# A change to a kernel

A Trainium2 kernel in raw Bass. Each change is traced through the code before it is run; then its result is given, and at the end why.

## The inputs

From the reference program:

~~~python
kernel_name = 'mk_adaln_d1_jaxref_r8_967b26'
~~~

The reference program's inputs, by name, type and shape:

~~~text
L0_attn_x: float32 [1, 2048, 128]
L0_attn_w_qkv: float32 [384, 128]
L0_attn_w_gated: float32 [128, 128]
L0_attn_w_proj: float32 [128, 128]
L0_attn_gn_weight: float32 [128]
L0_attn_gn_bias: float32 [128]
L0_ffn_weight_q: int8 [128, 128]
L0_ffn_weight_scale: float32 [128]
L0_ffn_bias: float32 [128]
L0_c: float32 [1, 128]
L0_wmod: float32 [128, 768]
~~~

## The kernel

This version passes the check below. Parts that the changes do not touch are left out, as marked.

~~~python
from contextlib import ExitStack
import numpy as np
import concourse.bass as bass
from concourse import mybir
F32 = mybir.dt.float32
BF16 = mybir.dt.bfloat16
I32 = mybir.dt.int32
ALU = mybir.AluOpType
ACT = mybir.ActivationFunctionType
AX = mybir.AxisListType
P = 128
T = 2048
C = 128
H, D = 16, 8
L = 32
NJ = P // L
NG = H // NJ
TILES = T // P
GT = 2
GROUPS = TILES // GT
GW = GT * P
NC = GW // L
EARLY = 4
BLOCKS = GT * NJ + 1
LN_EPS = 1e-5
Q_EPS = 1e-6
Q_MAX = 127.0
ROUND = 12582912.0
WIDTHS = dict(ident=P, rope=GT * 4 * C, carry=P, mask=L, kmask=L, jmask=NJ, until=NJ, heads=P)
# ... lines 30 to 33 left out
CONSTS = _n
def constants():
# ... lines 36 to 42 left out
    def frame(fn, sign):
        return fn(t[:, None] * freq[None, :])[:, None, :] * growth[None] ** (sign * t[:, None, None])
    def table(first, second):
        return np.stack([first, second], axis=2).reshape(GT, P, C)
    cq, sq, ck, sk = frame(np.cos, 1.0), frame(np.sin, 1.0), frame(np.cos, -1.0), frame(np.sin, -1.0)
    scale = D ** -0.5
    rope = np.concatenate([scale * table(cq, cq), table(ck, ck), scale * table(-sq, sq), table(-sk, sk)], axis=2)
    carry = np.zeros((H, 2, D // 2, H, 2, D // 2))
    for h in range(H):
# ... lines 52 to 57 left out
    c = {
        "ident": np.eye(P),
        "rope": rope.transpose(1, 0, 2).reshape(P, GT * 4 * C),
        "carry": carry.reshape(P, P),
        "mask": np.arange(L)[None, :] >= (p % L)[:, None],
# ... lines 63 to 68 left out
def build(nc, x, wqkvg, wproj, gn, wq8, frow, wmod, consts, out):
    with ExitStack() as ctx:
        def sb(name, shape, dt=F32):
            return ctx.enter_context(nc.sbuf_tensor(name, shape, dt))
        def sem(name):
            return ctx.enter_context(nc.semaphore(name))
        X = sb("X", [P, TILES, C])
        K = sb("K", [P, CONSTS])
# ... lines 77 to 102 left out
        wpart = sb("wpart", [C, 3, C], BF16)
        st1 = sb("st1", [P, TILES, 9])
        mv1 = sb("mv1", [P, TILES, 2])
        rs1 = sb("rs1", [P, TILES])
        XN = sb("XN", [P, 2, GT, C])
        HTR = sb("HTR", [C, GT, NJ, NJ, L])
        HT = sb("HT", [C, GROUPS, GW])
        SG = sb("SG", [C, T])
        T1 = sb("T1", [P, 2, 2 * C])
        T2 = sb("T2", [P, 2, 2 * C])
        QK = sb("QK", [P, 2, GT, 2 * C])
        QG = sb("QG", [C, 2, NG, GW])
        KX = sb("KX", [C, 2, NC, NJ, L])
        VX = sb("VX", [P, 3, NJ, GT * NG, NJ, D])
        VB = sb("VB", [P, 2, NJ, GT, C])
        AM = sb("AM", [P, 3, NJ * P])
        SC = sb("SC", [C, 2, BLOCKS, L])
        PV = sb("PV", [C, 2, BLOCKS, L])
        Y = sb("Y", [C, T])
        SGY = sb("SGY", [C, T])
# ... lines 123 to 129 left out
        WA = sb("WA", [C, C])
        WB = sb("WB", [C, C])
# ... lines 132 to 134 left out
        XB = sb("XB", [P, GROUPS, GT, C])
        st2 = sb("st2", [P, TILES, 9])
        mv2 = sb("mv2", [P, TILES, 2])
        rs2 = sb("rs2", [P, TILES])
        nb2 = sb("nb2", [P, TILES])
        Z = sb("Z", [P, 2, GT, C])
        ZC = sb("ZC", [P, 2, GT, C])
        H2 = sb("H2", [P, 3, GT, C])
        am = sb("am", [P, TILES])
        xs = sb("xs", [P, TILES])
        rx = sb("rx", [P, TILES])
        U = sb("U", [P, 2, GT, C])
        rbias = sb("rbias", [P, 2])
        XQ = sb("XQ", [C, 2, GW], BF16)
        OUT = sb("OUT", [P, GROUPS, GT, C])
        def bank(name):
            return ctx.enter_context(nc.psum_tensor(name, [P, 512], F32))
# ... lines 152 to 166 left out
        rope_loaded = [sem("rope_loaded0"), sem("rope_loaded1")]
        ht_tile, ht_first, v_first, qg_first = sem("ht_tile"), sem("ht_first"), sem("v_first"), sem("qg_first")
        st1_ready, vb_zeroed, qg1_zeroed = sem("st1_ready"), sem("vb_zeroed"), sem("qg1_zeroed")
        consts_loaded = sem("consts_loaded")
# ... lines 171 to 182 left out
        xn_ready, ht_psum, ht_ready = sem("xn_ready"), sem("ht_psum"), sem("ht_ready")
        qkv_psum, v_psum = sem("qkv_psum"), sem("v_psum")
        g_psum, g_ready = sem("g_psum"), sem("g_ready")
        rope_parts, qk_ready, vb_ready = sem("rope_parts"), sem("qk_ready"), sem("vb_ready")
        kt_psum, kx_ready = sem("kt_psum"), sem("kx_ready")
        qg_ready = sem("qg_ready")
        v_stored = [sem("v_stored0"), sem("v_stored1")]
        htr_ready, vx_first, vx_psum = sem("htr_ready"), sem("vx_first"), sem("vx_psum")
        vx_loaded = [sem(f"vx_loaded{b}") for b in range(3)]
        warm_zeroed = sem("warm_zeroed")
        states_zeroed = sem("states_zeroed")
        kv_psum, states_ready = sem("kv_psum"), sem("states_ready")
        prefix_ready, pv_zeroed = sem("prefix_ready"), sem("pv_zeroed")
        a_psum, a_ready, y_partial = sem("a_psum"), sem("a_ready"), sem("y_partial")
        y_psum, y_ready, gn_stats = sem("y_psum"), sem("y_ready"), sem("gn_stats")
        gn_step, gn_psum, gn_ve, gn_rstd = sem("gn_step"), sem("gn_psum"), sem("gn_ve"), sem("gn_rstd")
        gate_ready, prep_step = sem("gate_ready"), sem("prep_step")
# ... lines 200 to 211 left out
        values = nc.dram_tensor("values", (GROUPS, L, NJ * GW), F32, kind="Internal").ap()
# ... lines 213 to 216 left out
        def _(sp):
            def load_x(g, n):
                t = slice(GT * g, GT * (g + n))
                sp.dma_start(X[:, t, :], x_tiles[:, t, :]).then_inc(x_loaded[g], 16)
# ... lines 221 to 232 left out
            sp.dma_start(Frow[:].rearrange("p a c -> p (a c)"), frow.partition_broadcast(P)).then_inc(out_weights_loaded, 16)
            def store_v(g):
                b = g % 2
                sp.wait_ge(vb_ready, GT * g)
                sp.dma_start(values[g].rearrange("s (m x) -> m s x", m=NJ), VB[:, b, NJ - 1].rearrange("p i c -> p (i c)"))\
                    .then_inc(v_stored[b], 16)
            def load_v(g):
# ... lines 240 to 248 left out
                for j in range(NJ):
                    sp.dma_start(VX[L * j:L * j + L, b, :, :, j, :].rearrange("p m n e -> p (m n) e"), parts[j])\
                        .then_inc(vx_loaded[b], 16)
            store_v(1)
            for g in range(1, GROUPS):
                load_v(g)
# ... lines 255 to 264 left out
        def _(pool):
# ... lines 266 to 271 left out
            def ln1_root(g):
                t = slice(GT * g, GT * g + GT)
                pool.wait_ge(ln1_mv, GT * (g + 1))
                pool.tensor_tensor(rs1[:, t], mv1[:, t, 1], expo[:], ALU.pow).then_inc(ln1_rstd, 1)
            def center(g):
                pool.wait_ge(ln1_rstd, g + 1)
                if g == 2:
                    pool.wait_ge(ht_tile, GT)
                else:
                    pool.wait_ge(ht_psum, g - 2)
                for i in range(GT):
                    n = GT * g + i
                    pool.tensor_scalar(XN[:, g % 2, i, :], X[:, n, :], mv1[:, n, 0:1], rs1[:, n:n + 1],
                                       ALU.subtract, ALU.mult).then_inc(xn_ready, 1)
            def repeat_first(i):
                pool.wait_ge(ht_first, i + 1)
                tokens = HT[:, 0, P * i:P * i + P].rearrange("p (m t) -> p m t", m=NJ)
                pool.tensor_copy(HTR[:, i], tokens[:, :, None, :].to_broadcast([C, NJ, NJ, L])).then_inc(htr_ready, 1)
            def ln2_root(g):
                t = slice(GT * g, GT * g + GT)
                pool.wait_ge(ln2_mv, GT * (g + 1))
                pool.tensor_tensor(rs2[:, t], mv2[:, t, 1], expo[:], ALU.pow).then_inc(ln2_rstd, 1)
            def add_rotations(g, i):
                n = GT * g + i
                pool.wait_ge(rope_parts, 2 * (n + 1))
                if g >= 2:
                    pool.wait_ge(kv_psum, g - 1)
                pool.tensor_tensor(QK[:, g % 2, i, :], T1[:, n % 2, :], T2[:, n % 2, :], ALU.add).then_inc(qk_ready, 1)
            def gate_y(g):
                pool.wait_ge(y_ready, g + 1)
                pool.wait_ge(g_ready, g + 1)
                t = slice(GW * g, GW * g + GW)
                pool.tensor_tensor(SGY[:, t], Y[:, t], SG[:, t], ALU.mult).then_inc(gated_y, 1)
            def gated_weights():
                pool.wait_ge(gate_ready, 2)
                pool.tensor_tensor(gscale[:], Frow[:, 0, :], gate[:, 1, :], ALU.mult).then_inc(prep_step, 1)
                pool.tensor_tensor(WpG[:], Wp[:], gate[:, 0, :], ALU.mult).then_inc(prep_step, 1)
                pool.tensor_tensor(gbias[:], Frow[:, 1, :], gate[:, 1, :], ALU.mult).then_inc(gates_ready, 1)
                pool.wait_ge(prep_step, 1)
                pool.tensor_tensor(wf[:], wf0[:], gscale[:], ALU.mult).then_inc(prep_step, 1)
            def normed_weights():
                pool.wait_ge(prep_step, 2)
                pool.tensor_scalar(WpW[:], WpG[:], Gn[:, 0:1], None, ALU.mult).then_inc(gates_ready, 1)
                pool.tensor_scalar(WpB[:], WpG[:], Gn[:, 1:2], None, ALU.mult).then_inc(gates_ready, 1)
            def split_weights(k):
                part, rest, after = [(0, wf, wf1), (1, wf1, wf2), (2, wf2, None)][k]
                pool.wait_ge(prep_step, 3 + 2 * k)
                ins = pool.tensor_copy(wpart[:, part, :], rest[:])
                if after is None:
                    ins.then_inc(gates_ready, 1)
                else:
                    ins.then_inc(prep_step, 1)
                    pool.wait_ge(prep_step, 4 + 2 * k)
                    pool.tensor_tensor(after[:], rest[:], wpart[:, part, :], ALU.subtract).then_inc(prep_step, 1)
            pool.memset(QG[:, 0], 0.0).then_inc(qg_zeroed, 1)
            pool.memset(st2[:, :, 6:8], 0.0)
            pool.memset(st2[:, :, 8:9], C * LN_EPS)
            pool.memset(gst[:, 6 * GROUPS:6 * GROUPS + 2], 0.0)
            pool.memset(gst[:, 6 * GROUPS + 2:6 * GROUPS + 3], T * LN_EPS).then_inc(eps_ready, 1)
            ln1_root(0)
            ln1_root(1)
            repeat_first(0)
            add_rotations(0, 0)
            repeat_first(1)
            ln1_root(2)
            center(2)
            add_rotations(1, 0)
            add_rotations(1, 1)
            ln1_root(3)
            for g in range(GROUPS):
                if g + 3 < GROUPS:
                    center(g + 3)
                if g + 2 < GROUPS:
                    add_rotations(g + 2, 0)
                    add_rotations(g + 2, 1)
                if 1 <= g <= EARLY:
                    gate_y(g - 1)
                if g + 4 < GROUPS:
                    ln1_root(g + 4)
                if g == 3:
                    gated_weights()
                if g == 4:
                    normed_weights()
                if g in (5, 6, 7):
                    split_weights(g - 5)
            pool.wait_ge(gn_ve, 1)
            pool.tensor_tensor(grs[:], gve[:], expo[:, 0:1], ALU.pow).then_inc(gn_rstd, 1)
            def add_bias(g):
                pool.wait_ge(x2_ready, g + 1)
                pool.tensor_tensor(XB[:, g], X2[:, g], gbias[:, None, :].to_broadcast([P, GT, C]),
                                   ALU.add).then_inc(xb_ready, 1)
            def add_shift(g):
                pool.wait_ge(zc_ready, g + 1)
                if g >= 3:
                    pool.wait_ge(u_ready, GT * (g - 2))
                pool.tensor_tensor(H2[:, g % 3], ZC[:, g % 2], mrow[:, 1:2, :].to_broadcast([P, GT, C]), ALU.add)\
                    .then_inc(h2_ready, 1)
            pool.wait_ge(wb_ready, 1)
            for g in range(EARLY + 2, GROUPS):
                gate_y(g)
            ln2_root(0)
            ln2_root(1)
            ln2_root(2)
            for g in range(2, GROUPS - 1):
                add_shift(g - 2)
                add_bias(g - 2)
                ln2_root(g + 1)
            add_shift(GROUPS - 3)
            add_shift(GROUPS - 2)
            add_bias(GROUPS - 3)
            add_shift(GROUPS - 1)
            add_bias(GROUPS - 2)
            add_bias(GROUPS - 1)
        @block.scalar
        def _(act):
            act.dma_start(CWmod[:, 0:1 + 2 * C], wmod[:, 0:1 + 2 * C]).then_inc(mod_loaded, 16)
# ... lines 388 to 391 left out
            def norm_first(i):
                act.wait_ge(mcol_ready, 2)
                act.wait_ge(ht_tile, i + 1)
                act.activation(HT[:, 0, P * i:P * i + P], pF0[i][:, 0:P], ACT.Identity, bias=mcol[:, 0:1], scale=mcol[:, 1:2])\
                    .then_inc(ht_first, 1)
            def prefix_first():
                act.wait_ge(v_psum, GT)
                act.wait_ge(vb_zeroed, 1)
                for k in (NJ - 1, 0, 1, 2):
                    rows = slice(0, L * (k + 1))
                    act.copy(VB[rows, 0, k].rearrange("p i c -> p (i c)"), pA[1][rows, 0:GW]).then_inc(v_first, 1)
            def keep_rows():
                act.wait_ge(mod_psum, 2)
                act.copy(mrow[:], pA[0][:].rearrange("p (a c) -> p a c", a=4)).then_inc(mrow_ready, 1)
            def spread_v(i):
                act.wait_ge(vx_zeroed, 1)
                act.wait_ge(vx_psum, i + 1)
                for j in range(NJ):
                    rows = slice(L * j, L * j + L)
                    act.copy(VX[rows, 0, :, NG * i:NG * i + NG, j, :],
                             pV0[i][rows, :].rearrange("p (m n k e) -> p m n k e", m=NJ, n=NG, k=NJ)[:, :, :, j, :])\
                        .then_inc(vx_first, 1)
            def norm_in(g):
                act.wait_ge(ht_psum, g)
                act.activation(HT[:, g, :], pH[:, 0:GW], ACT.Identity, bias=mcol[:, 0:1], scale=mcol[:, 1:2])\
                    .then_inc(ht_ready, 1)
            def gate_in(g):
                act.wait_ge(g_psum, g + 1)
                act.activation(SG[:, GW * g:GW * g + GW], pH[:, GW:2 * GW], ACT.Silu).then_inc(g_ready, 1)
            def late_gates_in(k):
                act.wait_ge(g_psum, EARLY + 2 * (k + 1))
                t = GW * (EARLY + 2 * k)
                act.activation(SG[:, t:t + 2 * GW], pQ[k][:], ACT.Silu).then_inc(g_ready, 2)
            def spread_k(g):
                act.wait_ge(consts_loaded, 16)
                act.wait_ge(kt_psum, g + 1)
                if g >= 2:
                    act.wait_ge(a_psum, GT * (g - 1))
                for j in range(NJ):
                    act.activation(KX[:, g % 2, :, j, :], pK[:, GW:2 * GW].rearrange("p (n t) -> p n t", t=L), ACT.Copy,
                                   scale=const["jmask"][:, j:j + 1])\
                        .then_inc(kx_ready, 1)
            def spread_q(g):
                b = g % 2
                act.wait_ge(kt_psum, g + 1)
                if g == 1:
                    act.wait_ge(qg1_zeroed, 1)
                if g >= 2:
                    act.wait_ge(y_psum, g - 1)
                for q in range(NG):
                    rows = slice(L * q, L * q + L)
                    act.copy(QG[rows, b, q, :], pK[rows, 0:GW]).then_inc(qg_ready, 1)
            def keep_y(g):
                act.wait_ge(y_psum, g + 1)
                if g == GROUPS - 1:
                    act.wait_ge(gn_stats, GROUPS)
                act.copy(Y[:, GW * g:GW * g + GW], pY[:, 0:GW]).then_inc(y_ready, 1)
            def store_v(g):
                b = g % 2
                act.wait_ge(vb_ready, GT * g)
                act.dma_start(values[g].rearrange("s (m x) -> m s x", m=NJ), VB[:, b, NJ - 1].rearrange("p i c -> p (i c)"))\
                    .then_inc(v_stored[b], 16)
            norm_first(0)
            norm_first(1)
            norm_in(1)
            prefix_first()
            spread_k(0)
            keep_rows()
            spread_v(0)
            spread_v(1)
            for g in range(GROUPS):
                if g >= 1:
                    keep_y(g - 1)
                    if g + 1 < GROUPS:
                        store_v(g + 1)
                if g == 0:
                    norm_in(2)
                if g + 1 < GROUPS:
                    spread_q(g + 1)
                    spread_k(g + 1)
                if g + 3 < GROUPS:
                    norm_in(g + 3)
                if g < EARLY:
                    gate_in(g)
            keep_y(GROUPS - 1)
            def keep_x2(g):
                act.wait_ge(ln2_stats, GT * (g + 1))
                act.copy(X2[:, g], pP[g % 4][:, 0:GW].rearrange("p (i c) -> p i c", i=GT)).then_inc(x2_ready, 1)
            def normed_x(g):
                act.wait_ge(x2_ready, g + 1)
                act.wait_ge(nb2_ready, g + 1)
                if g >= 2:
                    act.wait_ge(zc_ready, g - 1)
                for i in range(GT):
                    n = GT * g + i
                    act.activation(Z[:, g % 2, i, :], X2[:, g, i, :], ACT.Identity, bias=nb2[:, n:n + 1],
                                   scale=rs2[:, n:n + 1]).then_inc(z_ready, 1)
            def quantize(g):
                b = g % 2
                act.wait_ge(rx_ready, g + 1)
                if g >= 2:
                    act.wait_ge(u_psum, g - 1)
                for i in range(GT):
                    n = GT * g + i
                    act.activation(U[:, b, i, :], H2[:, g % 3, i, :], ACT.Identity, bias=rbias[:, 0:1],
                                   scale=rx[:, n:n + 1]).then_inc(u_ready, 1)
            def unbias_tile(i):
                act.wait_ge(u_psum, GROUPS - 1 + i + 1)
                act.activation(XQ[:, (GROUPS - 1) % 2, P * i:P * i + P], pT[i][:, 0:P], ACT.Identity,
                               bias=rbias[:, 1:2]).then_inc(xq_ready, 1)
            def unbias(g):
                b = g % 2
                act.wait_ge(u_psum, g + 1)
                if g >= 2:
                    act.wait_ge(ffn_psum, g - 1)
                act.activation(XQ[:, b, :], pU[b][:, 0:GW], ACT.Identity, bias=rbias[:, 1:2]).then_inc(xq_ready, 1)
# ... lines 508 to 533 left out
        def _(dve):
            def ln1(g):
                dve.wait_ge(x_loaded[g], 16)
                dve.wait_ge(st1_ready, 1)
                for i in range(GT):
                    n = GT * g + i
                    dve.bn_stats(st1[:, n, 0:6], X[:, n, :]).then_inc(ln1_stats, 1)
                for i in range(GT):
                    n = GT * g + i
                    dve.wait_ge(ln1_stats, n + 1)
                    dve.bn_aggr(mv1[:, n, :], st1[:, n, :]).then_inc(ln1_mv, 1)
            def ln1_apply(g):
                dve.wait_ge(ln1_rstd, g + 1)
                for i in range(GT):
                    n = GT * g + i
                    dve.tensor_scalar(XN[:, g % 2, i, :], X[:, n, :], mv1[:, n, 0:1], rs1[:, n:n + 1],
                                      ALU.subtract, ALU.mult).then_inc(xn_first, 1)
            def rope(g, i):
                dve.wait_ge(rope_loaded[i], 16)
                n = GT * g + i
                ps = pQ[n % 2]
                dve.wait_ge(qkv_psum, n + 1)
                if n >= 2:
                    dve.wait_ge(qk_ready, n - 1)
                dve.tensor_tensor(T1[:, n % 2, :], ps[:, 0:2 * C], const["rope"][:, 4 * C * i:4 * C * i + 2 * C], ALU.mult).then_inc(rope_parts, 1)
                by_half = lambda u: u.rearrange("p (h r i) -> p h r i", r=2, i=D // 2)
                dve.tensor_tensor(by_half(T2[:, n % 2, :]), by_half(ps[:, 0:2 * C])[:, :, ::-1, :],
                                  by_half(const["rope"][:, 4 * C * i + 2 * C:4 * C * i + 4 * C]), ALU.mult).then_inc(rope_parts, 1)
            def prefix_v(g, i):
                b, n = g % 2, GT * g + i
                dve.wait_ge(consts_loaded, 16)
                if i == 0 and g >= 2:
                    dve.wait_ge(kv_psum, g - 1)
                    if g >= 3:
                        dve.wait_ge(v_stored[b], 16 * ((g - 1) // 2))
                dve.tensor_tensor(VB[:, b, :, i, :], pQ[n % 2][:, None, 2 * C:3 * C].to_broadcast([P, NJ, C]),
                                  const["until"][:, :, None].to_broadcast([P, NJ, C]), ALU.mult).then_inc(vb_ready, 1)
            def prefixes(g):
                dve.wait_ge(kv_psum, g + 1)
                if g >= 2:
                    dve.wait_ge(states_ready, GT * (g - 1))
                dve.tensor_tensor(PV[:, g % 2, 1:BLOCKS, :], pR[:, 0:GW].rearrange("p (k e) -> p k e", e=L),
                                  const["kmask"][:, None, :].to_broadcast([C, GT * NJ, L]), ALU.mult).then_inc(prefix_ready, 1)
            def states(g, i):
                b = g % 2
                if i == 0:
                    dve.wait_ge(prefix_ready, g + 1)
                    if g < 2:
                        dve.wait_ge(pv_zeroed, 1)
                    if g >= 2:
                        dve.wait_ge(y_psum, g - 1)
                    dve.tensor_tensor(SC[:, b, 0:NJ + 1, :], pR[:, None, GW:GW + L].to_broadcast([C, NJ + 1, L]),
                                      PV[:, b, 0:NJ + 1, :], ALU.add).then_inc(states_ready, 1)
                else:
                    dve.wait_ge(states_ready, GT * g + 1)
                    dve.tensor_tensor(SC[:, b, NJ + 1:BLOCKS, :], SC[:, b, NJ:NJ + 1, :].to_broadcast([C, NJ, L]),
                                      PV[:, b, NJ + 1:BLOCKS, :], ALU.add).then_inc(states_ready, 1)
            def mask_scores(n):
                dve.wait_ge(a_psum, n + 1)
                if n >= 3:
                    dve.wait_ge(y_partial, n - 2)
                dve.tensor_tensor(AM[:, n % 3, :].rearrange("p (m t) -> p m t", t=L),
                                  pA[n % 2][:].rearrange("p (m t) -> p m t", t=L),
                                  const["mask"][:, None, :].to_broadcast([P, NJ * NG, L]), ALU.mult)\
                    .then_inc(a_ready, 1)
            def group_stats(g):
                dve.wait_ge(y_ready, g + 1)
                dve.bn_stats(gst[:, 6 * g:6 * g + 6], Y[:, GW * g:GW * g + GW]).then_inc(gn_stats, 1)
            def gates(k):
                raw = mrow[:, ::3, :]
                if k == 0:
                    dve.wait_ge(mrow_ready, 1)
                    dve.scalar_tensor_tensor(gate_abs[:], raw, -1.0, raw, ALU.mult, ALU.max).then_inc(mod_step, 1)
                    dve.tensor_scalar(gate_sgn[:], raw, 0.0, 2.0, ALU.is_ge, ALU.mult).then_inc(mod_step, 1)
                elif k == 1:
                    dve.tensor_scalar(cb1[:], mrow[:, 2, :], 1.0, None, ALU.add)
                    dve.wait_ge(mod_step, 2)
                    dve.tensor_scalar(gate_big[:], gate_abs[:], 0.25, None, ALU.max).then_inc(mod_step, 1)
                else:
                    dve.wait_ge(mod_step, 3)
                    dve.scalar_tensor_tensor(gate[:], gate_sgn[:], -1.0, gate_big[:], ALU.add, ALU.mult)\
                        .then_inc(gate_ready, 1)
                    dve.wait_ge(out_weights_loaded, 16 * 4)
                    dve.tensor_copy(wf0[:], W8[:]).then_inc(gate_ready, 1)
            dve.memset(warm[:], 0.0).then_inc(warm_zeroed, 1)
            dve.memset(SC[:, 1, BLOCKS - 1, :], 0.0).then_inc(states_zeroed, 1)
            dve.memset(PV[:, :, 0, :], 0.0).then_inc(pv_zeroed, 1)
            dve.memset(QG[:, 1], 0.0).then_inc(qg1_zeroed, 1)
            dve.memset(VB[:, 0, 0:NJ - 1], 0.0).then_inc(vb_zeroed, 1)
            ln1(0)
            ln1(1)
            dve.wait_ge(mod_psum, 1)
            dve.tensor_copy(mcol[:, 0:1], pA[0][:, 0:1]).then_inc(mcol_ready, 1)
            dve.tensor_scalar(mcol[:, 1:2], pA[0][:, 1:2], 1.0, None, ALU.add).then_inc(mcol_ready, 1)
            ln1_apply(0)
            ln1_apply(1)
            dve.memset(VX[:, 2], 0.0).then_inc(vx2_zeroed, 1)
            def add_second():
                dve.wait_ge(rope_parts, 2 * GT)
                dve.wait_ge(qk_ready, 1)
                dve.tensor_tensor(QK[:, 0, 1, :], T1[:, 1, :], T2[:, 1, :], ALU.add).then_inc(qk_ready, 1)
            def spread_first():
                dve.wait_ge(kt_psum, 1)
                dve.wait_ge(qg_zeroed, 1)
                for q in range(NG):
                    rows = slice(L * q, L * q + L)
                    dve.tensor_copy(QG[rows, 0, q, :], pH[rows, GW:2 * GW]).then_inc(qg_first, 1)
            rope(0, 0)
            rope(0, 1)
            add_second()
            ln1(2)
            spread_first()
            rope(1, 0)
            rope(1, 1)
            prefix_v(1, 0)
            prefix_v(1, 1)
            for g in range(GROUPS):
                prefixes(g)
                states(g, 0)
                states(g, 1)
                mask_scores(GT * g)
                if g >= 1 and g + 2 < GROUPS:
                    rope(g + 2, 0)
                mask_scores(GT * g + 1)
                if g == 0:
                    ln1(3)
                    rope(2, 0)
                if g + 2 < GROUPS:
                    prefix_v(g + 2, 0)
                    rope(g + 2, 1)
                    prefix_v(g + 2, 1)
                if g >= 1:
                    group_stats(g - 1)
                if g + 4 < GROUPS:
                    ln1(g + 4)
                if g < 3:
                    gates(g)
            dve.wait_ge(y_psum, GROUPS)
            dve.bn_stats(gst[:, 6 * (GROUPS - 1):6 * GROUPS], pY[:, 0:GW]).then_inc(gn_stats, 1)
            dve.wait_ge(eps_ready, 1)
            dve.wait_ge(gn_stats, GROUPS)
            dve.bn_aggr(gmv[:, 0:2], gst[:]).then_inc(gn_step, 1)
            dve.wait_ge(gn_step, 1)
            dve.tensor_scalar(gmv[:, 2:3], gmv[:, 0:1], -1.0, None, ALU.mult).then_inc(gn_step, 1)
            dve.scalar_tensor_tensor(gmv[:, 1:2], gmv[:, 0:1], gmv[:, 0:1], gmv[:, 1:2], ALU.mult, ALU.add)\
                .then_inc(gn_step, 1)
            dve.wait_ge(gn_psum, 1)
            dve.tensor_copy(ghead[:], pR[:, 0:3]).then_inc(gn_step, 1)
            dve.tensor_tensor(nmw[:], pR[:, 2:3], Gn[:, 0:1], ALU.mult).then_inc(gn_step, 1)
            dve.wait_ge(gn_step, 4)
            dve.scalar_tensor_tensor(gve[:], ghead[:, 0:1], ghead[:, 2:3], ghead[:, 1:2], ALU.mult, ALU.add)\
                .then_inc(gn_ve, 1)
            dve.wait_ge(gn_step, 5)
            dve.wait_ge(gates_ready, 3)
            dve.tensor_scalar(WpN[:], WpG[:], nmw[:], None, ALU.mult).then_inc(gn_step, 1)
            dve.wait_ge(gn_step, 6)
            dve.wait_ge(gn_rstd, 1)
            dve.scalar_tensor_tensor(WB[:], WpN[:], grs[:], WpB[:], ALU.mult, ALU.add).then_inc(wb_ready, 1)
            def gate_y(g):
                dve.wait_ge(y_ready, g + 1)
                dve.wait_ge(g_ready, EARLY + 2)
                t = slice(GW * g, GW * g + GW)
                dve.tensor_tensor(SGY[:, t], Y[:, t], SG[:, t], ALU.mult).then_inc(gated_late, 1)
            for g in range(EARLY, EARLY + 2):
                gate_y(g)
            def shift(g):
                t = slice(GT * g, GT * g + GT)
                dve.wait_ge(ln2_rstd, g + 1)
                dve.scalar_tensor_tensor(nb2[:, t], mv2[:, t, 0], -1.0, rs2[:, t], ALU.mult, ALU.mult)\
                    .then_inc(nb2_ready, 1)
            def ln2(g):
                dve.wait_ge(proj_psum, g + 1)
                for i in range(GT):
                    dve.bn_stats(st2[:, GT * g + i, 0:6], pP[g % 4][:, P * i:P * i + P]).then_inc(ln2_stats, 1)
                for i in range(GT):
                    n = GT * g + i
                    dve.wait_ge(ln2_stats, n + 1)
                    dve.bn_aggr(mv2[:, n, :], st2[:, n, :]).then_inc(ln2_mv, 1)
            def modulate(g):
                dve.wait_ge(z_ready, GT * (g + 1))
                if g >= 2:
                    dve.wait_ge(h2_ready, g - 1)
                dve.tensor_tensor(ZC[:, g % 2], Z[:, g % 2], cb1[:, None, :].to_broadcast([P, GT, C]), ALU.mult)\
                    .then_inc(zc_ready, 1)
            def finish(g, i):
                b, n = g % 2, GT * g + i
                dve.wait_ge(ffn_psum, g + 1)
                dve.wait_ge(xb_ready, g + 1)
                dve.scalar_tensor_tensor(OUT[:, g, i, :], pF[b][:, P * i:P * i + P], xs[:, n:n + 1],
                                         XB[:, g, i, :], ALU.mult, ALU.add).then_inc(out_ready, 1)
            def absmax(g):
                t = slice(GT * g, GT * g + GT)
                dve.wait_ge(h2_ready, g + 1)
                dve.tensor_reduce(am[:, t], H2[:, g % 3], AX.X, ALU.max, apply_absolute_value=True)\
                    .then_inc(amax_ready, 1)
            def scale(g):
                t = slice(GT * g, GT * g + GT)
                dve.wait_ge(amax_ready, g + 1)
                dve.tensor_scalar(xs[:, t], am[:, t], Q_EPS, 1.0 / Q_MAX, ALU.max, ALU.mult).then_inc(xs_ready, 1)
            def inverse(g):
                t = slice(GT * g, GT * g + GT)
                dve.wait_ge(xs_ready, g + 1)
                dve.reciprocal(rx[:, t], xs[:, t]).then_inc(rx_ready, 1)
# ... lines 737 to 779 left out
        def _(pe):
            ident = const["ident"]
            def keep_warm(n, at=pA[0]):
                for _ in range(n):
                    pe.matmul(at[:, 0:P], warm[:], warm[:], start=True, stop=True)
            pe.wait_ge(warm_zeroed, 1)
            keep_warm(9)
            pe.wait_ge(mod_loaded, 16)
            pe.wait_ge(silu_ready, 1)
            pe.matmul(pA[0][:, 0:1], Wmod[:, 0:C], silu_c[:], start=True, stop=True)
            pe.matmul(pA[0][:, 1:2], Wmod[:, C:2 * C], silu_c[:], start=True, stop=True).then_inc(mod_psum, 1)
            def transpose_x(g):
                pe.wait_ge(ident_loaded, 16)
                if g == 1:
                    pe.wait_ge(xn_first, GT * 2)
                    pe.wait_ge(ht_first, 1)
                else:
                    pe.wait_ge(xn_ready, GT * (g - 1))
                    pe.wait_ge(ht_ready, g - 1)
                if g >= 4:
                    pe.wait_ge(g_ready, min(g - 3, EARLY))
                for i in range(GT):
                    ins = pe.transpose(pH[:, P * i:P * i + P], XN[:, g % 2, i, :], ident)
                ins.then_inc(ht_psum, 1)
            def project_qkv(g, i):
                n = GT * g + i
                pe.wait_ge(ht_ready, g)
                if g == 1:
                    pe.wait_ge(rope_parts, 2 * (n - 1))
                else:
                    pe.wait_ge(vb_ready, n - 1 - GT)
                tokens = HT[:, g, P * i:P * i + P]
                pe.matmul(pQ[n % 2][:, 0:3 * C], tokens, Wqkv[:], start=True, stop=True).then_inc(qkv_psum, 1)
            def project_gate(g):
                pe.wait_ge(ht_ready, min(g + 2, GROUPS - 1))
                if g >= 1:
                    pe.wait_ge(g_ready, g)
                pe.matmul(pH[:, GW:2 * GW], Wg[:], HT[:, g, :], start=True, stop=True).then_inc(g_psum, 1)
            def late_gate(g):
                k, half = (g - EARLY) // 2, (g - EARLY) % 2
                pe.wait_ge(vb_ready, TILES - GT)
                pe.matmul(pQ[k][:, GW * half:GW * half + GW], Wg[:], HT[:, g, :], start=True, stop=True)\
                    .then_inc(g_psum, 1)
            def transpose_qk(g):
                b = g % 2
                pe.wait_ge(kx_ready, NJ * g)
                if g >= 2:
                    pe.wait_ge(qg_ready, NG * (g - 1))
                for i in range(GT):
                    pe.wait_ge(qk_ready, GT * g + i + 1)
                    ins = pe.transpose(pK[:, P * i:P * i + P], QK[:, b, i, 0:C], ident)
                for i in range(GT):
                    ins = pe.transpose(pK[:, GW + P * i:GW + P * i + P], QK[:, b, i, C:2 * C], ident)
                ins.then_inc(kt_psum, 1)
            def add_prefixes(g):
                b = g % 2
                if g == 0:
                    pe.wait_ge(v_first, NJ)
                else:
                    pe.wait_ge(vb_ready, GT * g)
                    pe.wait_ge(states_ready, GT * g)
                for i in range(GT):
                    for q in range(NG):
                        ch = slice(L * q, L * q + L)
                        pe.matmul(pR[ch, P * i:P * i + P], QK[:, b, i, C + L * q:C + L * q + L], VB[:, b, :, i, ch],
                                  start=True, stop=True, skip_group_check=True)
            def carry_state(g):
                if g == 0:
                    pe.wait_ge(states_zeroed, 1)
                pe.matmul(pR[:, GW:GW + L], const["carry"], SC[:, (g - 1) % 2, BLOCKS - 1, :],
                          start=True, stop=True, skip_group_check=True).then_inc(kv_psum, 1)
            def scores(g, i):
                b, n = g % 2, GT * g + i
                if n == 0:
                    pe.wait_ge(mrow_ready, 1)
                elif n == 1:
                    pe.wait_ge(v_first, NJ)
                else:
                    pe.wait_ge(a_ready, n - 1)
                for m in range(NJ):
                    t = slice(P * i + L * m, P * i + L * m + L)
                    ins = pe.matmul(pA[n % 2][:, P * m:P * m + P],
                                    KX[:, b, NJ * i + m, :, :].rearrange("p j s -> p (j s)"), QG[:, b, :, t],
                                    start=True, stop=True)
                ins.then_inc(a_psum, 1)
            def times_v(g, i):
                n = GT * g + i
                pe.wait_ge(a_ready, n + 1)
                for m in range(NJ):
                    k = NJ * i + m
                    for q in range(NG):
                        ins = pe.matmul(pY[L * q:L * q + L, L * k:L * k + L],
                                        VX[:, g % 3, m, NG * i + q].rearrange("p j e -> p (j e)"),
                                        AM[:, n % 3, P * m + L * q:P * m + L * q + L],
                                        start=(k == 0), stop=False, skip_group_check=True)
                ins.then_inc(y_partial, 1)
            def times_states(g, i):
                b = g % 2
                pe.wait_ge(states_ready, GT * g + i + 1)
                for m in range(NJ):
                    k = NJ * i + m
                    for q in range(NG):
                        ins = pe.matmul(pY[L * q:L * q + L, L * k:L * k + L], SC[:, b, NJ * i + m, :],
                                        QG[:, b, q, L * k:L * k + L], start=False, stop=True, skip_group_check=True)
                if i == GT - 1:
                    ins.then_inc(y_psum, 1)
            def transpose_first(i):
                pe.wait_ge(ident_loaded, 16)
                pe.wait_ge(xn_first, i + 1)
                pe.transpose(pF0[i][:, 0:P], XN[:, 0, i, :], ident).then_inc(ht_tile, 1)
            def project_first(i):
                pe.wait_ge(weights_loaded, 16)
                pe.wait_ge(ht_first, i + 1)
                tokens = HT[:, 0, P * i:P * i + P]
                pe.matmul(pQ[i][:, 0:2 * C], tokens, Wqkv[:, 0:2 * C], start=True, stop=True).then_inc(qkv_psum, 1)
                pe.matmul(pA[1][:, P * i:P * i + P], tokens, Wqkv[:, 2 * C:3 * C], start=True, stop=True).then_inc(v_psum, 1)
            def transpose_qk_first(i):
                pe.wait_ge(qk_ready, i + 1)
                pe.wait_ge(ht_ready, 1)
                pe.transpose(pH[:, GW + P * i:GW + P * i + P], QK[:, 0, i, 0:C], ident)
                ins = pe.transpose(pK[:, GW + P * i:GW + P * i + P], QK[:, 0, i, C:2 * C], ident)
                if i == GT - 1:
                    ins.then_inc(kt_psum, 1)
            def values_first(i):
                pe.wait_ge(htr_ready, i + 1)
                if i == 1:
                    pe.wait_ge(qg_first, NG)
                for m in range(NJ):
                    ins = pe.matmul(pV0[i][:, P * m:P * m + P], HTR[:, i, m].rearrange("p j t -> p (j t)"), Wqkv[:, 2 * C:3 * C],
                                    start=True, stop=True)
                ins.then_inc(vx_psum, 1)
            keep_warm(2, pR)
            transpose_first(0)
            transpose_first(1)
            keep_warm(1, pR)
            project_first(0)
            project_first(1)
            transpose_x(1)
            pe.wait_ge(mod_rows_loaded, 16)
            pe.matmul(pA[0][:], silu_c[:].to_broadcast([C, P]), Wmod[:, 2 * C:6 * C], start=True, stop=True).then_inc(mod_psum, 1)
            transpose_qk_first(0)
            transpose_qk_first(1)
            values_first(0)
            project_qkv(1, 0)
            project_qkv(1, 1)
            pe.wait_ge(consts_loaded, 16)
            add_prefixes(0)
            carry_state(0)
            for g in range(GROUPS):
                b = g % 2
                if g == 0:
                    pe.wait_ge(qg_first, NG)
                else:
                    pe.wait_ge(qg_ready, NG * g)
                pe.wait_ge(kx_ready, NJ * (g + 1))
                scores(g, 0)
                if g == 0:
                    values_first(1)
                    scores(g, 1)
                    transpose_qk(g + 1)
                    pe.wait_ge(vx_first, GT * NJ)
                    transpose_x(2)
                else:
                    if g + 1 < GROUPS:
                        transpose_qk(g + 1)
                    if g + 2 < GROUPS:
                        project_qkv(g + 2, 0)
                    scores(g, 1)
                if g >= 1:
                    pe.wait_ge(y_ready, g)
                if g >= 1:
                    pe.wait_ge(vx_loaded[g % 3], 16 * NJ * ((g + 2) // 3))
                times_v(g, 0)
                times_states(g, 0)
                if g == 0:
                    project_qkv(g + 2, 0)
                if g + 2 < GROUPS:
                    project_qkv(g + 2, 1)
                if g < EARLY:
                    project_gate(g)
                if g + 3 < GROUPS and g >= 1:
                    transpose_x(g + 3)
                times_v(g, 1)
                times_states(g, 1)
                if g == 0:
                    transpose_x(3)
                if g + 1 < GROUPS:
                    add_prefixes(g + 1)
                    carry_state(g + 1)
            def residual(g):
                b = g % 4
                if g == 2:
                    pe.wait_ge(y_ready, GROUPS)
                if g == 3:
                    pe.wait_ge(ht_ready, GROUPS - 1)
                if g >= 4:
                    pe.wait_ge(x2_ready, g - 3)
                pe.matmul(pP[b][:, 0:GW], ident, X[:, GT * g:GT * g + GT, :].rearrange("p i c -> p (i c)"),
                          start=True, stop=False, skip_group_check=True)
            def project_out(g):
                b = g % 4
                if g < EARLY:
                    pe.wait_ge(gated_y, g + 1)
                elif g < EARLY + 2:
                    pe.wait_ge(gated_late, g - EARLY + 1)
                else:
                    pe.wait_ge(gated_y, g - 1)
                for i in range(GT):
                    t = slice(GW * g + P * i, GW * g + P * i + P)
                    dst = pP[b][:, P * i:P * i + P]
                    pe.matmul(dst, SG[:, t], WB[:], start=False, stop=False, skip_group_check=True)
                    ins = pe.matmul(dst, SGY[:, t], WA[:], start=False, stop=True, skip_group_check=True)
                ins.then_inc(proj_psum, 1)
            def transpose_u(g):
                b = g % 2
                pe.wait_ge(u_ready, GT * (g + 1))
                if g >= 2:
                    pe.wait_ge(xq_ready, g - 1)
                for i in range(GT):
                    ins = pe.transpose(pU[b][:, P * i:P * i + P], U[:, b, i, :], ident)
                ins.then_inc(u_psum, 1)
            def feed_forward(g):
                b = g % 2
                pe.wait_ge(xq_ready, g + 1)
                if g >= 2:
                    pe.wait_ge(out_ready, GT * (g - 1))
                for i in range(GT):
                    for w in range(3):
                        ins = pe.matmul(pF[b][:, P * i:P * i + P], XQ[:, b, P * i:P * i + P], wpart[:, w, :],
                                        start=(w == 0), stop=(w == 2))
                ins.then_inc(ffn_psum, 1)
            late_gate(EARLY)
            late_gate(EARLY + 1)
            residual(3)
            pe.wait_ge(gn_step, 3)
            pe.matmul(pR[:, 0:3], const["heads"], gmv[:], start=True, stop=True).then_inc(gn_psum, 1)
            late_gate(EARLY + 2)
            late_gate(EARLY + 3)
            residual(0)
            residual(1)
# ... lines 1020 to 1037 left out
            def transpose_tile(i):
                pe.wait_ge(u_ready, GT * (GROUPS - 1) + i + 1)
                pe.wait_ge(x2_ready, GROUPS)
                pe.transpose(pT[i][:, 0:P], U[:, (GROUPS - 1) % 2, i, :], ident).then_inc(u_psum, 1)
            def feed_forward_tile(i):
                pe.wait_ge(xq_ready, GROUPS - 1 + i + 1)
                for w in range(3):
                    ins = pe.matmul(pL[i][:, 0:P], XQ[:, (GROUPS - 1) % 2, P * i:P * i + P], wpart[:, w, :],
                                    start=(w == 0), stop=(w == 2))
                ins.then_inc(ffn_psum, 1)
# ... lines 1048 to 1052 left out
def kernel(**inputs):
# ... lines 1054 to 1070 left out
    args = [nc.dram_tensor(k, v.shape, mybir.dt.from_np(v.dtype), kind="ExternalInput").ap() for k, v in arrays.items()]
    out = nc.dram_tensor("out", (T, C), F32, kind="ExternalOutput").ap()
# ... lines 1073 to 1076 left out
~~~

## The check

Each version is built for the chip and then run in the instruction-level simulator with its race detector on. The run must end, and the outputs must be finite and agree with the reference within bounds. A version can fail by a data race, a semaphore race, a deadlock, NaN or inf, wrong values, a read of memory that it has not written, or a refusal by the build. The simulator fills memory that was never written with NaN and refuses most reads of bytes that still belong to an earlier tile.

## Change 1, to the kernel above

~~~diff
--- before.py
+++ after.py
@@ -348,12 +348,11 @@
                     gate_y(g - 1)
                 if g + 4 < GROUPS:
                     ln1_root(g + 4)
-                if g == 3:
+                if g == 6:
                     gated_weights()
-                if g == 4:
                     normed_weights()
-                if g in (5, 6, 7):
-                    split_weights(g - 5)
+            for k in range(3):
+                split_weights(k)
             pool.wait_ge(gn_ve, 1)
             pool.tensor_tensor(grs[:], gve[:], expo[:, 0:1], ALU.pow).then_inc(gn_rstd, 1)
             def add_bias(g):
@@ -462,17 +461,22 @@
             for g in range(GROUPS):
                 if g >= 1:
                     keep_y(g - 1)
-                    if g + 1 < GROUPS:
+                    if g + 1 < GROUPS - 1:
                         store_v(g + 1)
                 if g == 0:
                     norm_in(2)
                 if g + 1 < GROUPS:
                     spread_q(g + 1)
+                if 1 <= g < EARLY:
+                    gate_in(g)
+                if g + 1 < GROUPS:
                     spread_k(g + 1)
                 if g + 3 < GROUPS:
                     norm_in(g + 3)
-                if g < EARLY:
-                    gate_in(g)
+                if g == 0:
+                    gate_in(0)
+                if g + 2 == GROUPS - 1:
+                    store_v(GROUPS - 1)
             keep_y(GROUPS - 1)
             def keep_x2(g):
                 act.wait_ge(ln2_stats, GT * (g + 1))
@@ -648,26 +652,41 @@
             prefix_v(1, 0)
             prefix_v(1, 1)
             for g in range(GROUPS):
+                n = GT * g
                 prefixes(g)
                 states(g, 0)
-                states(g, 1)
-                mask_scores(GT * g)
-                if g >= 1 and g + 2 < GROUPS:
-                    rope(g + 2, 0)
-                mask_scores(GT * g + 1)
                 if g == 0:
+                    states(g, 1)
+                    mask_scores(n)
+                    mask_scores(n + 1)
                     ln1(3)
                     rope(2, 0)
-                if g + 2 < GROUPS:
-                    prefix_v(g + 2, 0)
-                    rope(g + 2, 1)
-                    prefix_v(g + 2, 1)
-                if g >= 1:
-                    group_stats(g - 1)
+                    prefix_v(2, 0)
+                    rope(2, 1)
+                    prefix_v(2, 1)
+                    ln1(4)
+                    continue
+                mask_scores(n)
+                states(g, 1)
+                group_stats(g - 1)
                 if g + 4 < GROUPS:
                     ln1(g + 4)
-                if g < 3:
-                    gates(g)
+                if g + 2 < GROUPS - 1:
+                    prefix_v(g + 2, 0)
+                    rope(g + 2, 0)
+                    mask_scores(n + 1)
+                    prefix_v(g + 2, 1)
+                    rope(g + 2, 1)
+                elif g + 2 < GROUPS:
+                    prefix_v(g + 2, 0)
+                    prefix_v(g + 2, 1)
+                    rope(g + 2, 0)
+                    mask_scores(n + 1)
+                    rope(g + 2, 1)
+                else:
+                    mask_scores(n + 1)
+                if 4 <= g < 7:
+                    gates(g - 4)
             dve.wait_ge(y_psum, GROUPS)
             dve.bn_stats(gst[:, 6 * (GROUPS - 1):6 * GROUPS], pY[:, 0:GW]).then_inc(gn_stats, 1)
             dve.wait_ge(eps_ready, 1)
@@ -808,6 +827,7 @@
                     pe.wait_ge(rope_parts, 2 * (n - 1))
                 else:
                     pe.wait_ge(vb_ready, n - 1 - GT)
+                    pe.wait_ge(rope_parts, 2 * (n - 1))
                 tokens = HT[:, g, P * i:P * i + P]
                 pe.matmul(pQ[n % 2][:, 0:3 * C], tokens, Wqkv[:], start=True, stop=True).then_inc(qkv_psum, 1)
             def project_gate(g):
@@ -818,6 +838,7 @@
             def late_gate(g):
                 k, half = (g - EARLY) // 2, (g - EARLY) % 2
                 pe.wait_ge(vb_ready, TILES - GT)
+                pe.wait_ge(rope_parts, 2 * TILES)
                 pe.matmul(pQ[k][:, GW * half:GW * half + GW], Wg[:], HT[:, g, :], start=True, stop=True)\
                     .then_inc(g_psum, 1)
             def transpose_qk(g):
@@ -925,44 +946,55 @@
             pe.wait_ge(consts_loaded, 16)
             add_prefixes(0)
             carry_state(0)
-            for g in range(GROUPS):
-                b = g % 2
-                if g == 0:
-                    pe.wait_ge(qg_first, NG)
-                else:
-                    pe.wait_ge(qg_ready, NG * g)
+            def values_here(g):
+                pe.wait_ge(y_ready, g)
+                pe.wait_ge(vx_loaded[g % 3], 16 * NJ * ((g + 2) // 3))
+            pe.wait_ge(qg_first, NG)
+            pe.wait_ge(kx_ready, NJ)
+            scores(0, 0)
+            values_first(1)
+            scores(0, 1)
+            transpose_qk(1)
+            pe.wait_ge(vx_first, GT * NJ)
+            transpose_x(2)
+            times_v(0, 0)
+            times_states(0, 0)
+            project_qkv(2, 0)
+            project_qkv(2, 1)
+            project_gate(0)
+            times_v(0, 1)
+            times_states(0, 1)
+            transpose_x(3)
+            add_prefixes(1)
+            carry_state(1)
+            for g in range(1, GROUPS):
+                pe.wait_ge(qg_ready, NG * g)
                 pe.wait_ge(kx_ready, NJ * (g + 1))
                 scores(g, 0)
-                if g == 0:
-                    values_first(1)
+                if g + 1 < GROUPS:
+                    transpose_qk(g + 1)
+                if g + 2 < GROUPS - 1:
+                    if g < EARLY:
+                        project_gate(g)
+                    values_here(g)
+                    times_v(g, 0)
+                    times_states(g, 0)
+                    project_qkv(g + 2, 0)
                     scores(g, 1)
-                    transpose_qk(g + 1)
-                    pe.wait_ge(vx_first, GT * NJ)
-                    transpose_x(2)
+                    project_qkv(g + 2, 1)
+                    if g < EARLY:
+                        pe.wait_ge(g_ready, g + 1)
+                    transpose_x(g + 3)
                 else:
-                    if g + 1 < GROUPS:
-                        transpose_qk(g + 1)
                     if g + 2 < GROUPS:
                         project_qkv(g + 2, 0)
+                        project_qkv(g + 2, 1)
                     scores(g, 1)
-                if g >= 1:
-                    pe.wait_ge(y_ready, g)
-                if g >= 1:
-                    pe.wait_ge(vx_loaded[g % 3], 16 * NJ * ((g + 2) // 3))
-                times_v(g, 0)
-                times_states(g, 0)
-                if g == 0:
-                    project_qkv(g + 2, 0)
-                if g + 2 < GROUPS:
-                    project_qkv(g + 2, 1)
-                if g < EARLY:
-                    project_gate(g)
-                if g + 3 < GROUPS and g >= 1:
-                    transpose_x(g + 3)
+                    values_here(g)
+                    times_v(g, 0)
+                    times_states(g, 0)
                 times_v(g, 1)
                 times_states(g, 1)
-                if g == 0:
-                    transpose_x(3)
                 if g + 1 < GROUPS:
                     add_prefixes(g + 1)
                     carry_state(g + 1)
~~~

### Trace

1. The hunks in order.
 - Pool: `gated_weights` and `normed_weights` move to g == 6 and the three `split_weights` go after the loop (`prep_step`, `gates_ready`, WpG, wf, wpart).
 - ACT: `gate_in(g)` for g = 1..3 moves between `spread_q` and `spread_k`; `store_v(7)` moves from g = 6 to the end of g = 5 (VB, `v_stored`, pH, SG).
 - DVE: the main loop is reordered. `states(g, 1)` follows the first mask, `prefix_v(g + 2, i)` comes before `rope(g + 2, i)` for g >= 1, and `gates` moves to g = 4..6 (pQ, VB, T1, T2, SC, mrow).
 - PE `project_qkv` and `late_gate`: a `rope_parts` wait is added (pQ).
 - PE main loop: g = 0 is written out, and for g = 1..4 the order is gate (only for g < EARLY), values, qkv, scores, qkv, transpose, with a different order for g = 5..7 (pH, pY, pQ, pA).

2. Pool weights. Does a moved count break? `prep_step` goes gscale 1, WpG 2, wf 3; `split_weights(0)` waits for 3, copies to 4, waits for 4, subtracts to 5; k = 1 gives 6 and 7; k = 2 waits for 7 and increments `gates_ready`. `gates_ready` is 1 from gbias, 3 after `normed_weights`, 4 at the end. `gated_weights` needs `gate_ready` 2, which DVE `gates(2)` gives at g = 6. Pool has already issued `add_rotations(7, 1)` at g = 5, so DVE is not waiting for anything behind this wait. DVE asks for `gates_ready` 3 only after its loop. This closes on the printed lines; the consumers of WA and wpart are partly left out.

3. ACT `store_v(7)`. It waits for `vb_ready` 14 before `keep_y(5)`. Can that block its own producer? DVE g = 5 issues `prefix_v(7, 0)` and `prefix_v(7, 1)` after `group_stats(4)`, which needs `y_ready` 5. `keep_y(4)` stands at the start of ACT g = 5, so it is already past. `prefix_v(7, 0)` waits for `kv_psum` 6 (`carry_state(5)`, at the end of PE g = 4) and `v_stored[1]` 48 (stores 1, 3, 5). All of these come earlier, so no cycle appears.

4. ACT gates against PE. At g = 1, PE issues `transpose_qk(2)` and then `project_gate(1)`, which waits for `ht_ready` 3 (`norm_in(3)`, ACT g = 0) and `g_ready` 1. ACT does `spread_q(2)` after `kt_psum` 3 and `y_psum` 1, then `gate_in(1)` on `g_psum` 2. PE's `pe.wait_ge(g_ready, g + 1)` before `transpose_x(4)` is met by that `gate_in(1)`, and it keeps the transpose into pH away from ACT's Silu read of the same bank. `project_gate(1)` follows the `ht_ready` 3 wait, so the last `norm_in` read of pH is over. Closed.

5. DVE `states(g, 1)` after `mask_scores(n)`. At g = 1, `mask_scores(2)` needs `a_psum` 3, from `scores(1, 0)`, which needs `a_ready` 1 and no `states_ready`. PE `times_states(1, 0)` needs `states_ready` 3, given by `states(1, 0)`. No cycle.

6. pQ reuse, the write side. `project_qkv(3, 0)` has n = 6 and writes pQ[0]. It waits for `vb_ready` 3, meaning `prefix_v(2, 0)` has read tile 4, and now for `rope_parts` 10, meaning both rope products of tile 4 are done. For n = 15 the values are 12 and 28. `late_gate` asks for 14 and 32. These waits cover the swapped order against overwriting.

7. pQ reuse, the read side. Which wait makes `prefix_v` see the new tile? Its read is `pQ[n % 2][:, None, 2 * C:3 * C]`. Its waits are `consts_loaded` and, for i == 0, `kv_psum` g - 1 and `v_stored`. None is on `qkv_psum`. That wait exists on DVE only in `rope`: `dve.wait_ge(qkv_psum, n + 1)`. Before the change every `prefix_v(g, i)` followed its own `rope(g, i)` on the queue and inherited the wait. At new g = 0 the order `rope(2, 0)`, `prefix_v(2, 0)` still holds. At g = 1 the order is `prefix_v(3, 0)`, `rope(3, 0)`.

8. Could another wait order `prefix_v(3, 0)` after `project_qkv(3, 0)`? What DVE has seen by then:
 - `kv_psum` 2: `carry_state(1)`, before the PE g = 1 trip.
 - `a_psum` 3: `scores(1, 0)`, the first matmuls of that trip.
 - `y_ready` 1: `keep_y(0)`.
 - `x_loaded[5]` and the `ln1` waits: no PE work.
 - `v_stored[1]` 16: `store_v(1)`.
 PE reaches `project_qkv(3, 0)` only after `transpose_qk(2)`, `project_gate(1)`, `times_v(1, 0)` and `times_states(1, 0)`. Nothing DVE waited for lies after it. In the other direction, the matmul's waits `vb_ready` 3 and `rope_parts` 10 are met by tile 4, whereas `prefix_v(3, 0)` makes `vb_ready` 5. So the PE write of pQ[0] and the DVE read of pQ[0] for n = 6 are unordered both ways. The Trainium skill's page on PSUM says that engines on the same bank and quadrant must be guarded by a semaphore.

9. The second tile. `prefix_v(3, 1)` follows `rope(3, 0)` (`qkv_psum` 7) and `mask_scores(3)` (`a_psum` 4). PE issues `project_qkv(3, 1)` after `scores(1, 1)`, so `qkv_psum` 8 is not implied and the same gap stands. At g = 5, `prefix_v(7, 0)` and `prefix_v(7, 1)` both precede `rope(7, 0)`, with the same gap. Only g = 0 is sound.

10. Would it hang first? DVE does not block in `prefix_v(3, 0)`; it reads tile 4's old columns and goes on to `rope(3, 0)`, which waits for `qkv_psum` 7. PE can deliver that: `times_v(1, 0)` needs `a_ready` 3 from `mask_scores(2)`, already issued, and `times_states(1, 0)` needs `states_ready` 3. So the run proceeds. Tile 4's values are finite, so NaN is not the first sign; VB for group 3 would hold wrong prefixes, with wrong outputs to follow if the race detector did not stop the run.

11. Weighing. The missing `qkv_psum` order for pQ exists on every schedule from g = 1 on, and a race detector meets it before any output is compared. Wrong values are the consequence behind it. The Pool, ACT and gate moves close. The forecast is a data race on pQ[0] between `project_qkv(3, 0)` on PE and `prefix_v(3, 0)` on DVE.

Verdict before the run: it fails with a data race (chance of passing: 4 in 100).

### Result

The version failed with a data race.

~~~text
PsumBankConflict: PSUM bank conflict (core 0): DVE READ(pQ0) and the earlier PE WRITE(pQ0) both use PSUM bank 1, partitions 0-31, and nothing orders them: the earlier instruction is PE instruction #180 and engine DVE is only synchronized with PE instructions through #142.
Prior Instruction I-1420 :  PE Matmult wait:S[rope_parts]>=10 out=[dt.float32@pQ0_set:[[512, 128], [1, 384]]] in=[dt.float32@Wqkvg_set:[[512, 128], [1, 384]], dt.float32@HT_set+768:[[2048, 128], [1, 128]]] start_tensor_calc=True stop_tensor_calc=True tile_size=(128, 128) tile_position=(0, 0)  update:S[qkv_psum]++1
Current Instruction I-750 : DVE TensorTensor wait:S[v_stored1]>=16 out=[dt.float32@VB_set+1024:[[2048, 128], [256, 4], [1, 128]]] in=[dt.float32@pQ0_set+256:[[512, 128], [0, 4], [1, 128]], dt.float32@K_set+1348:[[1480, 128], [1, 4], [0, 128]]] op=AluOpType.mult  update:S[vb_ready]++1
~~~

## Trying a fix

Steps 7 to 9 found this fault. I-1420 is `project_qkv(3, 0)`, PE #180, with `rope_parts` 10; I-750 is `prefix_v(3, 0)`, reading pQ0 at +256, with `v_stored1` 16. DVE's knowledge ends at PE #142. `prefix_v` needs its own `qkv_psum` n + 1, covering later tiles too.

~~~diff
--- before.py
+++ after.py
@@ -567,4 +567,5 @@
                 b, n = g % 2, GT * g + i
                 dve.wait_ge(consts_loaded, 16)
+                dve.wait_ge(qkv_psum, n + 1)
                 if i == 0 and g >= 2:
                     dve.wait_ge(kv_psum, g - 1)
~~~

Each projection increments `qkv_psum` once in tile order, so n + 1 orders every pQ read. Blocking is the new risk. For tile 6, PE needs `a_ready` 3 and `states_ready` 3, already issued by DVE. For tiles 14 and 15, PE projects before `scores(5, 1)` and needs only tiles 12 and 13 released. `store_v(7)` stays clear too. A hidden fault among the other moves or left-out lines is the remaining doubt. Chance of passing: 86 in 100.

The patched version passed the check.

The pass confirms that the `qkv_psum` wait in `prefix_v` cures the race and that no other fault stops this version; it was not run on a chip. The whole change stays; DVE only holds its queue until each tile is projected. Two forecast phrases are false: "orders every pQ read" omits `late_gates_in`, ordered by `g_psum`, and "needs only tiles 12 and 13 released" omits `ht_ready` 7 in `project_qkv`.

## Why change 1 failed

The deciding rule, from the Trainium skill's PSUM page: two engines on one bank and quadrant need a semaphore between them. Before the change, queue order behind `rope(g, i)` lent `prefix_v` that wait. The increment is attached to the matmul itself, so it marks completion. A chip can be harmed too: the read may take the old tile's columns, or collide with the write, which that page says raises an error and returns wrong data.

The trace in hindsight. Steps 7 and 8 decided it: the missing `qkv_psum` wait, then the unordered pair. Recounted, `vb_ready` 3 and 5, `rope_parts` 10, `kv_psum` 2 and `v_stored[1]` 16 hold. Step 10 is false where it says DVE "reads tile 4's old columns": nothing fixes that, and in the run the PE write was the earlier instruction. Step 11's "from g = 1 on" reaches only to g = 5, the last trip with a `prefix_v`. The unordered pairs step 9 adds, for tile 7 and group 7, follow from the code but were not run separately; the patched version's wait covers each. Its pass also answers, in the simulator, the doubts about hangs in steps 2, 3 and 5. Step 2 left the consumers of WA and wpart open because lines are left out.

To carry over. When a reader is moved ahead of another instruction on the same engine, check that some wait in front of its new place still orders it after the write that it reads. A wait added on the writer's side protects the old tile from being overwritten and does not tell the reader that the new one is there.
